# A change to a kernel

A Trainium2 kernel in raw Bass. Each change is traced through the code before it is run; then its result is given, and at the end why.

## The inputs

From the reference program:

~~~python
kernel_name = 'mk_seq_preln_d1_jaxref_r4_6cd3c4'
_drawn_inputs = setup_inputs
def setup_inputs(seed: int=0):
    np.random.seed(seed)
    _w = jnp.asarray
    def _L0_attn_setup():
        import jax, jax.numpy as jnp
        import numpy as np
        D_MODEL = 512
        N_QUERY = 4
        N_HEAD = 8
        D_HEAD = D_MODEL // (N_QUERY * N_HEAD)
        D_KV = D_HEAD * N_HEAD
        BATCH, SEQ = (2, 512)
        key = jax.random.key(seed)
        ks = jax.random.split(key, 5)
        w_scale = 1.0 / np.sqrt(D_MODEL).astype(np.float32)
        x = jax.random.normal(ks[0], (BATCH, SEQ, D_MODEL), jnp.float32)
        Wq = jax.random.normal(ks[1], (D_MODEL, D_MODEL), jnp.float32) * w_scale
        Wk = jax.random.normal(ks[2], (D_KV, D_MODEL), jnp.float32) * w_scale
        Wv = jax.random.normal(ks[3], (D_KV, D_MODEL), jnp.float32) * w_scale
        memory = jax.random.normal(ks[4], (D_KV, D_KV), jnp.float32) * 0.02
        memory_norm = jnp.ones((D_KV, 1), jnp.float32)
        memory_weight = jnp.ones((1,), jnp.float32)
        return dict(x=x, Wq=Wq, Wk=Wk, Wv=Wv, memory=memory, memory_norm=memory_norm, memory_weight=memory_weight)
    _L0_attn_in = _L0_attn_setup()
    def _L0_ffn_setup():
        import jax, jax.numpy as jnp
        import numpy as np
        _FP8_DTYPE = jnp.float8_e4m3fn
        _FP8_MAX = 448.0
        key = jax.random.key(seed)
        k_x, k_w = jax.random.split(key)
        B, S, IN, OUT = (2, 2048, 512, 512)
        x = jax.random.normal(k_x, (B, S, IN), dtype=jnp.float32)
        w_f32 = jax.random.normal(k_w, (OUT, IN), dtype=jnp.float32) * 0.02
        weight = w_f32.astype(_FP8_DTYPE)
        weight_scale = jnp.asarray(1.5, dtype=jnp.float32)
        input_scale = jnp.asarray(0.75, dtype=jnp.bfloat16)
        return {'x': x, 'weight': weight, 'weight_scale': weight_scale, 'input_scale': input_scale}
    _L0_ffn_in = _L0_ffn_setup()
    _d = {'L0_attn_x': _L0_attn_in['x'], 'L0_attn_Wq': _L0_attn_in['Wq'], 'L0_attn_Wk': _L0_attn_in['Wk'], 'L0_attn_Wv': _L0_attn_in['Wv'], 'L0_attn_memory': _L0_attn_in['memory'], 'L0_attn_memory_norm': _L0_attn_in['memory_norm'], 'L0_attn_memory_weight': _L0_attn_in['memory_weight'], 'L0_ffn_weight': _L0_ffn_in['weight'], 'L0_ffn_weight_scale': _L0_ffn_in['weight_scale'], 'L0_ffn_input_scale': _L0_ffn_in['input_scale']}
    _x0 = _d['L0_attn_x']
    _d['L0_attn_x'] = jax.random.normal(jax.random.fold_in(jax.random.key(seed), 1), (2, 2048, 512), dtype=_x0.dtype)
    del _x0
    return _d
def setup_inputs(seed=0):
    import zlib
    import numpy as np
    out = dict(_drawn_inputs(seed))
    spreads = {'L0_attn_memory_norm': (1.0, 0.2)}
    factors = {'L0_attn_Wk': 2.805, 'L0_attn_Wv': 2.705}
    for name, (base, spread) in spreads.items():
        noise = np.random.default_rng([zlib.crc32(name.encode()), seed]).standard_normal(out[name].shape)
        drawn = base * np.exp(spread * noise) if base else spread * noise
        out[name] = jnp.asarray(drawn.astype(out[name].dtype))
    for name, factor in factors.items():
        out[name] = (out[name] * factor).astype(out[name].dtype)
    return out
~~~

## The kernel

This version passes the check below. Parts that the changes do not touch are left out, as marked.

~~~python
import math
from contextlib import ExitStack
import concourse.bass as bass
import numpy as np
from concourse import mybir
from concourse.alu_op_type import AluOpType as ALU
F32 = mybir.dt.float32
BF16 = mybir.dt.bfloat16
F32R = mybir.dt.float32r
I32 = mybir.dt.int32
U8 = mybir.dt.uint8
ACT = mybir.ActivationFunctionType
AX = mybir.AxisListType
P = 128
BATCH, SEQ, DM = 2, 2048, 512
HEADS, QG, DH = 8, 4, 16
KV = HEADS * DH
CH = 512
CPB = SEQ // CH
NG = BATCH * CPB
TPC = CH // P
KT = DM // P
NT = NG * TPC
ST = SEQ // P
VW = 32
SPLIT = 3
NORM_COPIES = VW // HEADS
Q_PART = (0, 0, 0, 1, 1, 2)
K_PART = (0, 1, 2, 0, 1, 0)
TERMS = len(Q_PART)
ROWS = TERMS * DH
QK_LOADS = TERMS + SPLIT
HEAD_LOADS = QK_LOADS + 2
AUG = ROWS + SPLIT
SCALE = DH ** -0.5
LN_EPS = 1e-5
FP8_MAX = 448.0
ONE_FREE, TWO_FREE, THREE_FREE = 1, 2, 3
EARLY_UNITS = 2
SIXTEEN_FREE = 16
WARM_UP_TURNS = 20
LATE = 2
SLOTS = 3
LATE_TILE = ST - 1
RING = 3
LATE_AT = (5, 7)
UNIT_TILE = [0, 0, LATE_TILE] + [j for j in range(1, LATE_TILE) for _ in range(2)]
UNIT_HALF = [0, 1, 0] + [h for j in range(1, LATE_TILE) for h in range(2)]
UNITS = len(UNIT_TILE)
LAST_UNIT = {j: u for u, j in enumerate(UNIT_TILE)}
WEIGH_AT = {LAST_UNIT[j] + SLOTS: j for j in range(LATE_TILE)}
WEIGH_LATE_AT = (6, 24)
assert LATE_TILE % RING == 0
LAST_HEAD = NG * HEADS - 1
TILE_UNITS = ST // 2
LAST_UNITS = TPC * TILE_UNITS
LAST_RING = 2 * RING
LAST_PRODUCT_AT = (5, 6, 7, 8)
PREFETCH_FROM = CPB + 1
EXP_UNIT = 4 * math.log(2)
LOWEST = -126 / 4
ROUND = 1.5 * 2.0 ** 21 + 127 / 4
LATE_STEPS = 7
LEADING = 1.35546875
LEADING_BITS = -2 ** 31 + int((LEADING - 1) * 2 ** 23)
POWER = (-0.7377522587776184, 2.045482635498047, -2.835566759109497, 2.6208724975585938, -1.8281514644622803)
GUARD_MARGIN = 1.02
GUARD_LIMIT = 130.0 / (EXP_UNIT * GUARD_MARGIN)
GUARD_OFFSET = 3.0 / EXP_UNIT
GUARD_STEPS = 10
DECODE_STEPS = 8
FLOAT8_STEPS = 6
FFN_PRODUCT_AT = (10, 14, 18, 22)
MEMORY_AT = (12, 26)
WEIGHT_PAIR = KT - 1
WEIGHT_TURN_AT = (22, 24, 26, 28)
def attention_ffn(nc, x, Wq, Wk, Wv, memory, memory_norm, memory_weight, weight, weight_scale, input_scale, out,
# ... lines 78 to 80 left out
    sigma_kept = nc.dram_tensor("sigma_kept", (NG * QG, P, CH), F32, kind="Internal").ap()
    with ExitStack() as ctx:
        def sb(name, shape, dt):
            return ctx.enter_context(nc.sbuf_tensor(name, shape, dt))
        def sem(name):
            return ctx.enter_context(nc.semaphore(name))
        ps = ctx.enter_context(nc.psum_tensor("ps", [P, 8, 512], F32))
        resid = sb("resid", [P, NT, DM], F32)
        ident = sb("ident", [P, P], F32)
        ident_bf = sb("ident_bf", [P, P], BF16)
        head_ones = sb("head_ones", [P, P], BF16)
# ... lines 92 to 157 left out
        gm_parts = gm_space[:, 2 * P:2 * P + SPLIT * P].rearrange("p (i s) -> p i s", i=SPLIT)
        tp = [ps[:, i, :] for i in (0, 1)]
        pj = [ps[:, i, :] for i in (2, 3, 5, 6)]
        vp = ps[:, 4, :]
        n2 = ps[:, 7, :]
        k_norm = (vp[:, 0:1], n2[:, 0:1])
        ranges_turned = n2[0:1, P:P + BATCH * P].rearrange("p (b s) -> p b s", b=BATCH)
        sc = [ps[:, 2 * i:2 * i + 2, :] for i in range(SLOTS)]
        acc = [ps[:, i, :] for i in (6, 7)]
        v_bank = [vp] * (NG - 2) + [tp[1], vp]
        am = acc[1][:, 0:2 * (KV + 1)].rearrange("p (b c) -> p b c", b=2)
        ffn_ps = acc[0]
        weight_tp = acc[0][:, 0:CH // 2].bitcast(BF16)
        last_ffn_tp = [ps[:, i, 0:CH // 2].bitcast(BF16) for i in range(2)]
        last_ffn = [ps[:, 2 + t, :] for t in range(TPC)]
        x_loaded = [sem(f"x_loaded{i}") for i in range(2)]
        x_tile_loaded = [sem(f"x_tile_loaded{t}") for t in range(TPC)]
# ... lines 175 to 244 left out
        pv_done = sem("pv_done")
        acc_read = sem("acc_read")
# ... lines 247 to 263 left out
            def load_x(c, par):
                sp.dma_start(resid[:, bass.ds(c * TPC, TPC), :], x_tiles[:, bass.ds(c * TPC, TPC), :])\
                    .then_inc(x_loaded[par], 16)
# ... lines 267 to 323 left out
            def store_v(c, par):
                sp.wait_ge(v_tile_ready, c + 1 + ONE_FREE)
                sp.dma_start(v_dst(c), v_tiles[:, par, :, :, :].rearrange("p h t w -> p h (t w)")).then_inc(v_stored[par], 16)
            def store_guard(b):
                sp.wait_ge(guard_rows_ready, (b + 1) * SPLIT)
                for c in range(b * CPB, (b + 1) * CPB):
                    for i in range(SPLIT):
                        sp.dma_start(guard[c * HEADS:(c + 1) * HEADS, i, :].rearrange("h (o s) -> o h s", o=QG),
                                     guard_rows[0:P:NORM_COPIES, i, :])\
                            .then_inc(guard_stored, 16)
            def prefetch(o):
                if o < 2:
                    load_qk(o, 0, o, o, operands_loaded[o])
                elif o == 2:
                    for h in range(2):
                        load_guard(h, h, operands_loaded[h])
                elif o == 3:
                    for h in range(2):
                        load_v(0, h, h)
            def v_dst(c):
                return v_aug[bass.ds(c, 1), :, :, :].rearrange("a h p w -> p (a h) w")
            def load_qk(n, g, h, par, done):
                for r in range(TERMS):
                    sp.dma_start(q_st[r * DH:r * DH + DH, par, :],
                                 q_aug[bass.ds(n, 1), Q_PART[r] * DH:Q_PART[r] * DH + DH, :].rearrange("a r s -> (a r) s"))\
                        .then_inc(done, 16)
                b4 = (g // CPB) * CPB
                first = 0
                for rows in (SPLIT * DH, 2 * DH, DH):
                    sp.dma_start(k_st[first:first + rows, par, :].rearrange("r (c s) -> r c s", c=CPB), k_src(b4, h, rows))\
                        .then_inc(done, 16)
                    first += rows
            def k_src(b4, h, rows):
                return k_aug[bass.ds(b4 * HEADS, CPB * HEADS), 0:rows, :]\
                    .rearrange("(c h) r s -> h r c s", c=CPB)[h, :, :, :]
            def load_sigma(i):
                sp.dma_start(sigma_st, sigma_kept[bass.ds(i, 1), :, :].rearrange("a p s -> (a p) s")).then_inc(sigma_loaded, 16)
            def load_v(g, h, par):
                sp.dma_start(v_st[:, par, :, :].rearrange("p (c t) w -> p c (t w)", c=CPB), v_src((g // CPB) * CPB, h))\
                    .then_inc(operands_loaded[par], 16)
            def v_src(b4, h):
                return v_aug[bass.ds(b4, CPB), h, :, :].rearrange("c p w -> p c w")
            def load_guard(n, par, done):
                sp.dma_start(q_st[ROWS:AUG, par, :], guard[bass.ds(n, 1), :, :].rearrange("a i s -> (a i) s"))\
                    .then_inc(done, 16)
# ... lines 369 to 398 left out
            def load_block(g, h):
                n = g * HEADS + h
                par = h % 2
                sp.wait_ge(pv_done, (n - 1) * ST)
                load_qk(n, g, h, par, operands_loaded[par])
                load_v(g, h, par)
                load_guard(n, par, operands_loaded[par])
                if par == 0:
                    load_sigma(g * QG + h // 2)
            for h in range(2, HEADS):
                load_block(0, h)
            def store_chunk(g):
                sp.wait_ge(y_ready, (g + 1) * TPC + ONE_FREE)
                sp.dma_start(out_tiles[:, bass.ds(g * TPC, TPC), :], y_out[:, :, :]).then_inc(y_stored, 16)
            def turn_tile(tile):
                sp.wait_ge(xq_ready, tile + 1)
                sp.wait_ge(y_ready, tile + ONE_FREE)
                sp.sem_inc(turn_begun, 1)
                for k in range(KT):
                    sp.dma_start(xqT[:, k, :], xq_now[:, k * P:k * P + P], transpose=True).then_inc(xqT_loaded, 16)
# ... lines 419 to 435 left out
        def _(pool_e):
            pool_e.memset(ident[:, :], 0.0).then_inc(zeros_set, 1)
            pool_e.memset(ident_bf[:, :], 0.0).then_inc(zeros_set, 1)
            pool_e.memset(head_ones[:, :], 1.0).then_inc(zeros_set, 1)
            pool_e.wait_ge(zeros_set, 3)
            for m in (ident, ident_bf):
                pool_e.affine_select(out=m[:, :], in_=m[:, :], compare_op=ALU.not_equal, fill=1.0, base=0,
                                     pattern=[[-1, P]], channel_multiplier=1).then_inc(consts_set, 1)
# ... lines 444 to 458 left out
            def rstd_of(c, par):
                pool_e.wait_ge(moments_ready, c + 1)
                pool_e.tensor_tensor(var_eps[:, :], moments[:, par, :, 1], eps[:, :], ALU.add)\
                    .then_inc(eps_added, 1)
                pool_e.wait_ge(eps_added, c + 1)
                pool_e.tensor_tensor(rstd[:, par, :], var_eps[:, :], minus_half[:, :], ALU.pow).then_inc(rstd_ready, 1)
            def bound_roots(b):
                pool_e.wait_ge(bound_in, 2 * b + 2)
                pool_e.tensor_tensor(bound[:, 4:6, b:b + 1], bound[:, 2:4, b:b + 1], half[:, 0:2].unsqueeze(2), ALU.pow)\
                    .then_inc(bound_root, 1)
# ... lines 469 to 505 left out
        def _(act):
# ... lines 507 to 516 left out
            def copy_weight(j):
                act.wait_ge(w_turned, j + 1)
                if j < KT:
                    dst, src = wqT[:, :, j * P:j * P + P], ps[:, j, :].rearrange("p (k o) -> p k o", k=KT)
                else:
                    dst, src = (wkT, wvT)[j - KT][:, :, :].rearrange("p k o -> p (k o)"), ps[:, j, :]
                act.activation(dst, src, ACT.Copy, scale=SCALE / EXP_UNIT if j == KT else 1.0).then_inc(w_copied, 1)
            for j in range(KT):
                copy_weight(j)
            def copy_xnT(c, par, ks, first=False):
                if not first:
                    act.wait_ge(v_proj_ready, c)
                for k in ks:
                    act.wait_ge(tp_ready, c * KT + k + 1)
                    act.activation(xnT[:, par, k, :], tp[k % 2], ACT.Copy).then_inc(xnT_ready, 1)
            def first_part(c, o):
                i = c * (QG + 1) + o
                act.wait_ge(proj_ready, i + 1)
                act.wait_ge(parts_stored[o], 16 * SPLIT * (c + 1))
                act.activation(parts[:, o, 0, :], pj[i % len(pj)], ACT.Copy).then_inc(part1_ready, 1)
            def exp_neg(c, o):
                i = c * QG + o
                act.activation(neg[:, o % 2, :], pj[(c * (QG + 1) + o) % len(pj)], ACT.Relu, scale=-1.0).then_inc(neg_ready, 1)
                if i >= 2:
                    act.wait_ge(sigma_ready, i - 1)
                act.wait_ge(neg_ready, i + 1)
                act.activation(epos[:, o % 2, :], neg[:, o % 2, :], ACT.Exp, scale=-1.0).then_inc(epos_ready, 1)
            def second_part(c, o):
                i = c * (QG + 1) + o
                act.wait_ge(rest_ready, i + 1)
                act.activation(parts[:, o, 1, :], pj[i % len(pj)], ACT.Copy).then_inc(part2_ready, 1)
            def square_keys(c):
                act.wait_ge(proj_ready, c * (QG + 1) + QG + 1)
                act.wait_ge(n2_ready, 2 * c)
                act.activation(k_sq[:, :], pj[(c * (QG + 1) + QG) % len(pj)], ACT.Square).then_inc(sq_ready, 1)
            def copy_v(c, par):
                act.wait_ge(v_proj_ready, c + 1 + ONE_FREE)
                act.wait_ge(v_stored[par], (c - par) * 8 + 16)
                act.wait_ge(scal, 4)
                act.activation(v_tiles[:, par, :, :, 0:DH], v_bank[c].rearrange("p (t h d) -> p h t d", t=TPC, h=HEADS),
                               ACT.Copy, scale=w_dot).then_inc(v_tile_ready, 1)
            def chunk(c, par):
                for o in range(QG + 1):
                    first_part(c, o)
                    if o < QG:
                        exp_neg(c, o)
                    if o > 0:
                        second_part(c, o - 1)
                copy_xnT(c + 1, 1 - par, range(KT // 2))
                second_part(c, QG)
                if c < NG - 2:
                    copy_v(c, par)
                copy_xnT(c + 1, 1 - par, range(KT // 2, KT))
            def last_chunk(c, par):
                for o in range(QG + 1):
                    if o == QG:
                        square_keys(c)
                    first_part(c, o)
                    if o < QG:
                        exp_neg(c, o)
                    if o > 0:
                        second_part(c, o - 1)
                copy_v(c - 1, 1 - par)
                second_part(c, QG)
                copy_v(c, par)
# ... lines 582 to 609 left out
        def _(pe):
            pe.sem_inc(v_proj_ready, ONE_FREE)
            pe.wait_ge(consts_set, 6)
            for i in range(WARM_UP_TURNS):
                pe.transpose(n2[:, 0:P], ident[:, :], ident[:, :])
            def turn_weight(j):
                pe.wait_ge(wq_loaded[j] if j < KT else wkv_loaded, 16 if j < KT else 32)
                for k in range(KT):
                    src = wq_raw[:, j, k * P:k * P + P] if j < KT else wkv_raw[:, j - KT, k * P:k * P + P]
                    last = pe.transpose(ps[:, j, k * P:k * P + P], src, ident[:, :])
                last.then_inc(w_turned, 1)
            for j in range(KT):
                turn_weight(j)
            def turn_xn(c, ks):
                pe.wait_ge(xn_ready, c + 1)
                for k in ks:
                    pe.wait_ge(xnT_ready, c * KT + k + 1)
                    for t in range(TPC):
                        last = pe.transpose(tp[k % 2][:, t * P:t * P + P], xn[:, t, k * P:k * P + P], ident[:, :])
                    last.then_inc(tp_ready, 1)
            def query_norms(c):
                pe.wait_ge(sq_ready, c * (QG + 1) + QG)
                pe.wait_ge(n2_used, 2 * c + 1)
                for o in range(QG):
                    rows = slice(VW * o, VW * o + VW)
                    last = pe.matmul(n2[rows, :], head_ones[:, rows], q_sq[:, o, :], start=True, stop=True,
                                     tile_position=(0, VW * o))
                last.then_inc(n2_ready, 1)
            def key_norms(c):
                pe.wait_ge(sq_ready, c * (QG + 1) + QG + 1)
                pe.wait_ge(n2_used, 2 * c + 2)
                pe.matmul(n2, head_ones_r[:, :], k_sq[:, :], start=True, stop=True).then_inc(n2_ready, 1)
            def mean_key_norm(b):
                pe.wait_ge(k_mean_ready, b + 1)
                pe.matmul(k_norm[b], head_ones[:, :], k_mean_sq[:, b:b + 1], start=True, stop=True).then_inc(k_mean_norm, 1)
            def project(c, par, o, ks):
                i = c * (QG + 1) + o
                for k in ks:
                    if o == 0:
                        pe.wait_ge(xnT_ready, c * KT + k + 1 + TWO_FREE)
                    w = wqT[:, k, o * P:o * P + P] if o < QG else wkT[:, k, :]
                    last = pe.matmul(pj[i % len(pj)], w, xnT[:, par, k, :], start=(k == 0), stop=(k == KT - 1))
                if KT - 1 in ks:
                    last.then_inc(proj_ready, 1)
            def project_v(c, par, t):
                for k in range(KT):
                    last = pe.matmul(v_bank[c][:, t * P:t * P + P], xnT[:, par, k, t * P:t * P + P], wvT[:, k, :],
                                     start=(k == 0), stop=(k == KT - 1))
                if t == TPC - 1:
                    last.then_inc(v_proj_ready, 1)
# ... lines 660 to 682 left out
            def last_chunk(c, par):
# ... lines 684 to 701 left out
                for b in range(BATCH):
                    last = pe.transpose(ranges_turned[:, b, :], bound[:, 6, b:b + 1], ident[:, :])
                last.then_inc(ranges_ready, 1)
                for t in range(1, TPC):
                    project_v(c, par, t)
            pe.wait_ge(w_copied, 2)
            turn_xn(0, range(KT // 2))
            pe.wait_ge(w_copied, KT)
            for k in range(KT // 2):
                project(0, 0, 0, range(k, k + 1))
                turn_xn(0, range(KT // 2 + k, KT // 2 + k + 1))
            project(0, 0, 0, range(KT // 2, KT))
            for j in (KT, KT + 1):
                turn_weight(j)
            for c in range(NG - 1):
                chunk(c, c % 2, first_guard=c == CPB)
            last_chunk(NG - 1, (NG - 1) % 2)
            def strip(dst, par, j, q):
                for c in range(P // VW):
                    keys = j * P + c * VW
                    last = pe.matmul(dst[VW * c:VW * c + VW, :], k_st[0:AUG, par, keys:keys + VW],
                                     q_st[0:AUG, par, q * CH:q * CH + CH], start=True, stop=True)
                return last
            def unit_scores(unit, par, j, half_u):
                for x in range(2):
                    last = strip(sc[unit % SLOTS][:, x, :], par, j, 2 * half_u + x)
                return last
            def score_early_units():
                for u in range(EARLY_UNITS):
                    unit_scores(u, 0, UNIT_TILE[u], UNIT_HALF[u]).then_inc(early_scores, 1)
            pe.wait_ge(key_ones_loaded, 16)
            pe.wait_ge(operands_loaded[0], 16 * HEAD_LOADS)
            pe.wait_ge(v_tile_ready, NG)
            pe.wait_ge(part3_ready, NG * (QG + 1) - 2)
            score_early_units()
            pe.wait_ge(wide_ready, 1)
            bound_too_wide = pe.value_load(wide[0:1, 0:1], min_val=0, max_val=1)
            with pe.If(bound_too_wide):
                pe.wait_ge(v_tile_ready, NG + ONE_FREE)
                pe.wait_ge(part3_ready, NG * (QG + 1))
                with pe.Fori(0, NG * HEADS) as n:
                    pe.wait_ge(gm_loaded, n * (16 * QK_LOADS) + 16 * QK_LOADS)
                    for u in range(QG * TPC):
                        pe.wait_ge(gm_scores_used, n * (QG * TPC) + u + ONE_FREE)
                        for c4 in range(CPB):
                            last = pe.matmul(ps[:, c4, :], q_st[0:ROWS, 0, u * P:u * P + P],
                                             k_st[0:ROWS, 0, c4 * CH:c4 * CH + CH], start=True, stop=True)
                        last.then_inc(gm_scores, 1)
                    pe.wait_ge(gm_scores_used, n * (QG * TPC) + QG * TPC + ONE_FREE)
                    pe.transpose(ps[0:QG * TPC, 6, 0:P], row_max[:, :], ident[:, :]).then_inc(gm_turned, 1)
                pe.wait_ge(gm_loaded, 16 * QK_LOADS * (NG * HEADS + 1) + 32)
                score_early_units()
                pe.wait_ge(early_scores, 2 * EARLY_UNITS)
            for u in range(EARLY_UNITS):
                pe.wait_ge(early_scores, u + 1)
                pe.sem_inc(scores_ready, 1)
            pe.wait_ge(v_tile_ready, NG + ONE_FREE)
            pe.wait_ge(part3_ready, NG * (QG + 1))
            def scores(n, par, u):
                unit = n * UNITS + u
                if unit < EARLY_UNITS:
                    return
                pe.wait_ge(probs_ready, unit - SLOTS + 1 + THREE_FREE)
                unit_scores(unit, par, UNIT_TILE[u], UNIT_HALF[u]).then_inc(scores_ready, 1)
            def late_strip(n, par, d):
                if d == 0:
                    pe.wait_ge(acc_read, n + TWO_FREE)
                else:
                    pe.wait_ge(late_taken, n * LATE + 1)
                strip(acc[1 - par], par, LATE_TILE, 2 + d).then_inc(late_scores, 1)
            def weigh(n, par, j, held, places, first, last_tile):
                by_place = held.rearrange("p (i c s) -> p c i s", c=P // VW, s=VW)
                for c in range(P // VW):
                    last = pe.matmul(acc[par][VW * c:VW * c + VW, :].rearrange("v (i s) -> v i s", s=VW)[:, places, :],
                                     v_st[:, par, j, :], by_place[:, c, places, :], start=first, stop=last_tile)
                return last
            def weigh_v(n, par, j):
                weigh(n, par, j, probs[:, j % RING, :], slice(0, QG * TPC), j == 0, j == LATE_TILE - 1).then_inc(pv_done, 1)
            def weigh_late(n, par, half_t):
                middle = QG * TPC // 2
                if half_t == 0:
                    weigh(n, par, LATE_TILE, late_probs, slice(0, middle), False, False)
                else:
                    pe.wait_ge(late_ready, n + 1)
                    weigh(n, par, LATE_TILE, late_probs, slice(middle, 2 * middle), False, False).then_inc(pv_done, 1)
            def ffn_product(tile, n, k):
                if k == 0:
                    if n < LAST_HEAD:
                        pe.wait_ge(late_taken, n * LATE + LATE)
                    else:
                        pe.wait_ge(acc_read, n + TWO_FREE)
                    pe.wait_ge(xqT_loaded, (tile + 1) * 16 * KT + SIXTEEN_FREE)
                for c in range(P // VW):
                    last = pe.matmul(ffn_ps[VW * c:VW * c + VW, :], xqT[:, k, VW * c:VW * c + VW], wT_ffn[:, k, :],
                                     start=(k == 0), stop=(k == KT - 1))
                if k == KT - 1:
                    last.then_inc(ffn_ready, 1)
            def memory_products(i, half_q):
                if half_q == 0:
                    if i == 0:
                        pe.wait_ge(scal, 4)
                    pe.wait_ge(sigma_loaded, i * 16 + 16)
                    pe.wait_ge(late_taken, 2 * i * LATE + LATE)
                else:
                    pe.wait_ge(am_used, i * 2 + 1 + ONE_FREE)
                for t in range(2):
                    for c in range(P // VW):
                        tokens = (2 * half_q + t) * P + c * VW
                        last = pe.matmul(am[VW * c:VW * c + VW, t, :], sigma_st[:, tokens:tokens + VW], mem_aug[:, :],
                                         start=True, stop=True)
                last.then_inc(am_ready, 1)
            def turn_ffn_weight(k, n):
                if k == 0:
                    pe.wait_ge(late_taken, n * LATE + LATE)
                    pe.wait_ge(dec, KT * DECODE_STEPS)
                else:
                    pe.wait_ge(wf_copied, k)
                for a in range(KT):
                    last = pe.transpose(weight_tp[:, a * P:a * P + P], w_val[:, a, k * P:k * P + P], ident_bf[:, :])
                last.then_inc(wf_turned, 1)
            def head(n):
                par, trip = n % 2, n // 2
                ffn = trip - HEADS // 2
                pe.wait_ge(operands_loaded[par], (trip + 1) * 16 * HEAD_LOADS)
                for u in range(UNITS):
                    scores(n, par, u)
                    if u == SLOTS:
                        pe.wait_ge(acc_read, n + 1)
                        if par == 1:
                            pe.wait_ge(am_used, trip * 2 + 2 + ONE_FREE)
                        elif trip == WEIGHT_PAIR + 1:
                            pe.wait_ge(wf_copied, KT)
                        elif ffn > 0:
                            pe.wait_ge(y_ready, ffn + ONE_FREE)
                    if u in WEIGH_AT:
                        weigh_v(n, par, WEIGH_AT[u])
                    elif u + UNITS in WEIGH_AT and n > 0:
                        weigh_v(n - 1, 1 - par, WEIGH_AT[u + UNITS])
                    if u in LATE_AT:
                        late_strip(n, par, LATE_AT.index(u))
                    if u in WEIGH_LATE_AT:
                        weigh_late(n, par, WEIGH_LATE_AT.index(u))
                    if par == 0:
                        if u in MEMORY_AT:
                            memory_products(trip, MEMORY_AT.index(u))
                    elif ffn >= 0:
                        if u in FFN_PRODUCT_AT:
                            ffn_product(ffn, n, FFN_PRODUCT_AT.index(u))
                    elif trip == WEIGHT_PAIR and u in WEIGHT_TURN_AT:
                        turn_ffn_weight(WEIGHT_TURN_AT.index(u), n)
            def last_scores(v):
                unit = LAST_HEAD * UNITS + v
                t, pair = divmod(v, TILE_UNITS)
                by_tile = q_st[0:AUG, 1, :].rearrange("r (q t s) -> r t q s", q=QG, t=TPC)[:, t, :, :]
                pe.wait_ge(probs_ready, unit - SLOTS + 1 + THREE_FREE)
                for x in range(2):
                    for c in range(P // VW):
                        keys = (2 * pair + x) * P + c * VW
                        last = pe.matmul(sc[unit % SLOTS][VW * c:VW * c + VW, x, :], k_st[0:AUG, 1, keys:keys + VW], by_tile,
                                         start=True, stop=True)
                last.then_inc(scores_ready, 1)
            def last_weigh(v):
                t, pair = divmod(v, TILE_UNITS)
                by_place = last_probs[:, v % LAST_RING, :, :, :].rearrange("p x q (c s) -> p x c q s", c=P // VW)
                if pair == 0:
                    if t == 0:
                        pe.wait_ge(acc_read, LAST_HEAD + 1)
                        pe.wait_ge(am_used, LAST_HEAD // 2 * 2 + 2 + ONE_FREE)
                    elif t == 1:
                        pe.wait_ge(y_ready, (NG - 1) * TPC + ONE_FREE)
                    else:
                        pe.wait_ge(acc_read, LAST_HEAD + t - 1 + TWO_FREE)
                for x in range(2):
                    for c in range(P // VW):
                        last = pe.matmul(acc[1 - t % 2][VW * c:VW * c + VW, 0:QG * VW].rearrange("v (q s) -> v q s", q=QG),
                                         v_st[:, 1, 2 * pair + x, :], by_place[:, x, c, :, :],
                                         start=(pair == 0 and x == 0), stop=(pair == TILE_UNITS - 1 and x == 1))
                last.then_inc(pv_done, 1)
            for n in range(LAST_HEAD):
                head(n)
            pe.wait_ge(operands_loaded[1], (LAST_HEAD // 2 + 1) * 16 * HEAD_LOADS)
            for v in range(LAST_UNITS):
                last_scores(v)
                if v + UNITS in WEIGH_AT:
                    weigh_v(LAST_HEAD - 1, 0, WEIGH_AT[v + UNITS])
                if v >= SLOTS:
                    last_weigh(v - SLOTS)
                if v in LAST_PRODUCT_AT:
                    ffn_product((NG - 1) * TPC - 1, LAST_HEAD, LAST_PRODUCT_AT.index(v))
            for v in range(LAST_UNITS - SLOTS, LAST_UNITS):
                pe.wait_ge(probs_ready, LAST_HEAD * UNITS + v + 1 + THREE_FREE)
                last_weigh(v)
            def last_ffn_turn(t):
                pe.wait_ge(xq_ready, (NG - 1) * TPC + t + 1)
                if t >= 2:
                    pe.wait_ge(xqT_ready, t - 1)
                for k in range(KT):
                    last = pe.transpose(last_ffn_tp[t % 2][:, k * P:k * P + P], xq[:, t, k * P:k * P + P], ident_bf[:, :])
                last.then_inc(xq_turned, 1)
            def last_ffn_product(t):
                pe.wait_ge(xqT_ready, t + 1)
                for k in range(KT):
                    last = pe.matmul(last_ffn[t], last_xqT[:, t, k, :], wT_ffn[:, k, :], start=(k == 0), stop=(k == KT - 1))
                last.then_inc(ffn_ready, 1)
            last_ffn_turn(0)
            for t in range(1, TPC):
                last_ffn_turn(t)
                last_ffn_product(t - 1)
            last_ffn_product(TPC - 1)
        @block.vector
        def _(dve):
            dve.sem_inc(am_used, ONE_FREE)
            dve.sem_inc(acc_read, TWO_FREE)
            dve.sem_inc(n2_used, ONE_FREE)
            dve.sem_inc(gm_scores_used, ONE_FREE)
            dve.sem_inc(y_ready, ONE_FREE)
            def statistics(c):
                for t in range(TPC):
                    if c == 0:
                        dve.wait_ge(x_tile_loaded[t], 16)
                    last = dve.bn_stats(stats[:, t, :], resid[:, bass.ds(c * TPC + t, 1), :].rearrange("p a d -> p (a d)"))
                last.then_inc(stats_ready, 1)
            def mean_and_variance(par):
                for t in range(TPC):
                    last = dve.bn_aggr(moments[:, par, t, :], stats[:, t, :])
                last.then_inc(moments_ready, 1)
            def normalise(c, par):
                dve.wait_ge(rstd_ready, c + 1)
                dve.wait_ge(tp_ready, c * KT)
                for t in range(TPC):
                    last = dve.tensor_scalar(xn[:, t, :], resid[:, bass.ds(c * TPC + t, 1), :].rearrange("p a d -> p (a d)"),
                                             moments[:, par, t, 0:1], rstd[:, par, t:t + 1], ALU.subtract, ALU.mult)
                last.then_inc(xn_ready, 1)
            statistics(0)
            dve.wait_ge(stats_ready, 1)
            mean_and_variance(0)
            normalise(0, 0)
            dve.wait_ge(e_neg_ready, 1)
            dve.tensor_scalar(one_plus, e_neg, 1.0, None, ALU.add).then_inc(scal, 1)
            dve.wait_ge(scal, 1)
            dve.reciprocal(w_mem, one_plus).then_inc(scal, 1)
            dve.wait_ge(scal, 2)
            dve.tensor_scalar(w_dot, w_mem, -1.0, 1.0, ALU.mult, ALU.add).then_inc(scal, 1)
            dve.tensor_scalar(mem_aug[:, 0:KV], mem_aug[:, 0:KV], w_mem, None, ALU.mult).then_inc(scal, 1)
            dve.tensor_copy(s_col, s_raw[:, :]).then_inc(scal, 1)
            dve.wait_ge(scal, 5)
            dve.reciprocal(inv_s, s_col).then_inc(scal, 1)
            dve.tensor_tensor(sw, s_col, ws_col, ALU.mult).then_inc(scal, 1)
            def last_part(c, o):
                i = c * (QG + 1) + o
                dve.wait_ge(part2_ready, i + 1)
                dve.tensor_tensor(parts[:, o, 2, :], pj[i % len(pj)], parts[:, o, 1, :], ALU.subtract).then_inc(part3_ready, 1)
            def largest_norm(c, of_keys):
                dve.wait_ge(n2_ready, 2 * c + of_keys + 1)
                dve.tensor_reduce(norm2[:, c:c + 1, of_keys], n2, AX.X, ALU.max).then_inc(n2_used, 1)
            def decode_weight(a):
                first = a * DECODE_STEPS
                mag, sign, twice = tile_work
                if a == 0:
                    dve.wait_ge(w8_loaded, 16)
                    for o in range(QG + 1):
                        dve.wait_ge(parts_stored[o], 16 * SPLIT * (NG + 1))
                dve.tensor_copy(mag, w8[:, a, :].bitcast(U8)).then_inc(dec, 1)
                dve.wait_ge(dec, first + 1)
                dve.tensor_scalar(sign, mag, 128.0, 128.0, ALU.is_ge, ALU.mult).then_inc(dec, 1)
                dve.wait_ge(dec, first + 2)
                dve.tensor_tensor(mag, mag, sign, ALU.subtract).then_inc(dec, 1)
                dve.wait_ge(dec, first + 3)
                dve.tensor_scalar(mag.bitcast(I32), mag, 960.0, 2.0 ** 20, ALU.add, ALU.mult).then_inc(dec, 1)
                dve.wait_ge(dec, first + 4)
                dve.tensor_scalar(twice, mag, 2.0, -2.0 ** -6, ALU.mult, ALU.add).then_inc(dec, 1)
                dve.wait_ge(dec, first + 5)
                dve.tensor_tensor(mag, mag, twice, ALU.min).then_inc(dec, 1)
                dve.tensor_scalar(sign, sign, -2.0 / 128.0, 1.0, ALU.mult, ALU.add).then_inc(dec, 1)
                dve.wait_ge(dec, first + 7)
                dve.tensor_tensor(w_val[:, a, :], mag, sign, ALU.mult).then_inc(dec, 1)
            def guard_sums(b):
                dve.wait_ge(n2_used, (b + 1) * CPB * 2 + ONE_FREE)
                dve.wait_ge(keys_summed, (b + 1) * CPB)
                chunks, step = slice(b * CPB, (b + 1) * CPB), b * GUARD_STEPS
                dve.tensor_reduce(k_total[:, b:b + 1], k_sum[:, chunks], AX.X, ALU.add).then_inc(gd, 1)
                dve.tensor_reduce(bound[:, 0, b:b + 1], norm2[:, chunks, 0], AX.X, ALU.max).then_inc(gd, 1)
                dve.tensor_reduce(bound[:, 1, b:b + 1], norm2[:, chunks, 1], AX.X, ALU.max).then_inc(gd, 1)
                dve.wait_ge(gd, step + 1)
                dve.scalar_tensor_tensor(k_mean_sq[:, b:b + 1], k_total[:, b:b + 1], 1.0 / SEQ ** 2, k_total[:, b:b + 1],
                                         ALU.mult, ALU.mult).then_inc(k_mean_ready, 1)
                dve.wait_ge(gd, step + 3)
                dve.tensor_tensor(bound[:, 2, b:b + 1], bound[:, 0, b:b + 1], bound[:, 1, b:b + 1], ALU.mult).then_inc(bound_in, 1)
            def guard_products(b):
                dve.wait_ge(k_mean_norm, b + 1)
                dve.tensor_tensor(bound[:, 3, b:b + 1], bound[:, 0, b:b + 1], k_norm[b], ALU.mult).then_inc(bound_in, 1)
            def guard_range(b):
                dve.wait_ge(bound_root, b + 1)
                dve.tensor_tensor(bound[:, 6, b:b + 1], bound[:, 4, b:b + 1], bound[:, 5, b:b + 1], ALU.add).then_inc(range_ready, 1)
            def guard_value(b):
                step = b * GUARD_STEPS + 3
                dve.tensor_tensor(bound[:, 7, b:b + 1], bound[:, 4, b:b + 1], bound[:, 5, b:b + 1], ALU.subtract).then_inc(gd, 1)
                dve.wait_ge(gd, step + 1)
                dve.tensor_scalar(bound[:, 8, b:b + 1], bound[:, 7, b:b + 1], -GUARD_MARGIN / 2, GUARD_OFFSET, ALU.mult, ALU.add)\
                    .then_inc(gd, 1)
                dve.wait_ge(gd, step + 2)
                dve.tensor_copy(guard_bf[:, b, 0:1], bound[:, 8, b:b + 1]).then_inc(gd, 1)
                dve.wait_ge(gd, step + 3)
                dve.tensor_tensor(guard_rest[:, b:b + 1], bound[:, 8, b:b + 1], guard_bf[:, b, 0:1], ALU.subtract).then_inc(gd, 1)
                dve.wait_ge(gd, step + 4)
                dve.tensor_copy(guard_bf[:, b, 1:2], guard_rest[:, b:b + 1]).then_inc(gd, 1)
                dve.wait_ge(gd, step + 5)
                dve.tensor_tensor(guard_bf[:, b, 2:3], guard_rest[:, b:b + 1], guard_bf[:, b, 1:2], ALU.subtract).then_inc(gd, 1)
                dve.wait_ge(gd, step + 6)
                dve.tensor_copy(guard_parts[:, b, :], guard_bf[:, b, :]).then_inc(gd, 1)
            def fill_guard_rows(b):
                dve.wait_ge(gd, (b + 1) * GUARD_STEPS)
                if b == 0:
                    dve.wait_ge(ones_set, 2)
                else:
                    dve.wait_ge(guard_stored, 16 * CPB * SPLIT)
                for i in range(SPLIT):
                    dve.tensor_scalar(guard_rows[:, i, :], ones_row[:, :], guard_parts[:, b, i:i + 1], None, ALU.mult)\
                        .then_inc(guard_rows_ready, 1)
            def add_sigma(c, o):
                dve.wait_ge(epos_ready, c * QG + o + 1)
                dve.wait_ge(sigma_stored[o], 16 * (c + 1))
                dve.scalar_tensor_tensor(sigma[:, o, :], epos[:, o % 2, :], -1.0, pj[(c * (QG + 1) + o) % len(pj)],
                                         ALU.add, ALU.max).then_inc(sigma_ready, 1)
            def sum_keys(c):
                i = c * (QG + 1) + QG
                dve.wait_ge(part1_ready, i + 1)
                dve.tensor_reduce(k_sum[:, c:c + 1], pj[i % len(pj)], AX.X, ALU.add).then_inc(keys_summed, 1)
            def rest(c, o):
                i = c * (QG + 1) + o
                here = pj[i % len(pj)]
                dve.wait_ge(part1_ready, i + 1)
                dve.tensor_tensor(here, here, parts[:, o, 0, :], ALU.subtract).then_inc(rest_ready, 1)
            def chunk(c, par, first_guard=False):
                for o in range(QG + 1):
                    if o < QG:
                        add_sigma(c, o)
                    else:
                        sum_keys(c)
                    rest(c, o)
                    if o >= 1:
                        last_part(c, o - 1)
                    elif c > 0:
                        largest_norm(c - 1, 1)
                    if o == 1:
                        dve.wait_ge(stats_ready, c + 2)
                        mean_and_variance(1 - par)
                    if first_guard:
                        if o == 0:
                            guard_sums(0)
                        elif o == 1:
                            guard_products(0)
                        elif o == 3:
                            guard_range(0)
                            guard_value(0)
                            fill_guard_rows(0)
                    if o == 2:
                        normalise(c + 1, 1 - par)
                last_part(c, QG)
                largest_norm(c, 0)
                if c + 2 < NG:
                    dve.wait_ge(x_loaded[par], (c - par) * 8 + 32)
                    statistics(c + 2)
            def last_chunk(c):
                for o in range(QG):
                    add_sigma(c, o)
                    rest(c, o)
                    if o >= 1:
                        last_part(c, o - 1)
                    else:
                        largest_norm(c - 1, 1)
                largest_norm(c, 0)
                largest_norm(c, 1)
                sum_keys(c)
                guard_sums(1)
                guard_products(1)
                rest(c, QG)
                guard_range(1)
            dve.wait_ge(x_loaded[1], 16)
            statistics(1)
            for c in range(NG - 1):
                chunk(c, c % 2, first_guard=c == CPB)
            last_chunk(NG - 1)
            dve.wait_ge(ranges_ready, 1)
            dve.tensor_reduce(widest[0:1, :], ranges_turned, AX.XY, ALU.max).then_inc(widest_ready, 1)
            dve.wait_ge(widest_ready, 1)
            dve.tensor_scalar(wide[0:1, :], widest[0:1, :], GUARD_LIMIT, None, ALU.is_gt).then_inc(wide_ready, 1)
            guard_value(1)
            last_part(NG - 1, QG - 1)
            last_part(NG - 1, QG)
            fill_guard_rows(1)
            dve.wait_ge(wide_ready, 1)
            bound_too_wide = dve.value_load(wide[0:1, 0:1], min_val=0, max_val=1)
            with dve.If(bound_too_wide):
                with dve.Fori(0, NG * HEADS) as n:
                    for u in range(QG * TPC):
                        dve.wait_ge(gm_scores, n * (QG * TPC) + u + 1)
                        dve.tensor_reduce(row_max[:, u:u + 1], ps[:, 0:CPB, :], AX.XY, ALU.max).then_inc(gm_scores_used, 1)
                    dve.wait_ge(gm_turned, n + 1)
                    turned = ps[0:QG * TPC, 6, 0:P]
                    dve.tensor_scalar(gm_parts[:, 0, :], turned, -1.0, None, ALU.mult).then_inc(gm_step, 1)
                    dve.wait_ge(gm_step, n * 3 + 1)
                    dve.scalar_tensor_tensor(gm_rest[:, :], turned, -1.0, gm_parts[:, 0, :], ALU.mult, ALU.subtract)\
                        .then_inc(gm_step, 1)
                    dve.wait_ge(gm_step, n * 3 + 2)
                    dve.tensor_copy(gm_parts[:, 1, :], gm_rest[:, :]).then_inc(gm_step, 1)
                    dve.wait_ge(gm_step, n * 3 + 3)
                    dve.tensor_tensor(gm_parts[:, 2, :], gm_rest[:, :], gm_parts[:, 1, :], ALU.subtract).then_inc(gm_split, 1)
                dve.wait_ge(gm_stored, 16 * (NG * HEADS + 1))
# ... lines 1111 to 1128 left out
            def add_head(n, par, g, h):
                dve.wait_ge(pv_done, n * ST + ST)
                dve.transpose(by_token[:, :, :, :].rearrange("p q t v -> p (q t v)"), acc[par]).then_inc(acc_read, 1)
                dve.wait_ge(acc_read, n + 1 + TWO_FREE)
                dve.reciprocal(rden[:, :, :], by_token[:, :, :, DH]).then_inc(rden_ready, 1)
                dve.wait_ge(rden_ready, n + 1)
                dve.tensor_tensor(head_out[:, :, :, :], by_token[:, :, :, 0:DH],
                                  rden[:, :, :].unsqueeze(3).to_broadcast([P, QG, TPC, DH]), ALU.mult)\
                    .then_inc(head_out_ready, 1)
                dve.wait_ge(head_out_ready, n + 1)
                cols = resid[:, bass.ds(g * TPC, TPC), :].rearrange("p t (q f) -> p q t f", q=QG)[:, :, :, bass.ds(h * DH, DH)]
                dve.tensor_tensor(cols, cols, head_out[:, :, :, :], ALU.add)
# ... lines 1141 to 1153 left out
            def tile_moments(i):
                dve.drain()
                dve.bn_stats(stats[:, 0, :], resid[:, bass.ds(i, 1), :].rearrange("p a d -> p (a d)"))
                dve.drain()
                dve.bn_aggr(moments[:, 0, 0, :], stats[:, 0, :]).then_inc(f_moments, 1)
# ... lines 1159 to 1177 left out
            def ffn_out(g, t):
                dve.wait_ge(ffn_ready, g * TPC + t + 1)
                dve.wait_ge(y_stored, g * 16 + 16)
                dve.scalar_tensor_tensor(y_out[:, bass.ds(t, 1), :].rearrange("p a d -> p (a d)"), ffn_ps, sw,
                                         resid[:, bass.ds(g * TPC + t, 1), :].rearrange("p a d -> p (a d)"),
                                         ALU.mult, ALU.add).then_inc(y_ready, 1)
            def add_memory(g, q, half_q):
                i = (g * QG + q) * 2 + half_q
                dve.wait_ge(am_ready, i + 1)
                dve.reciprocal(rnorm[:, :], am[:, :, KV]).then_inc(rnorm_ready, 1)
                dve.wait_ge(rnorm_ready, i + 1)
                for t in range(2):
                    row = resid[:, bass.ds(g * TPC + 2 * half_q + t, 1), bass.ds(q * KV, KV)].rearrange("p a d -> p (a d)")
                    last = dve.scalar_tensor_tensor(row, am[:, t, 0:KV], rnorm[:, t:t + 1], row, ALU.mult, ALU.add)
                last.then_inc(am_used, 1)
            def copy_ffn_weight():
                for k in range(KT):
                    dve.wait_ge(wf_turned, k + 1)
                    dve.tensor_copy(wT_ffn[:, k, :], weight_tp).then_inc(wf_copied, 1)
# ... lines 1197 to 1206 left out
            def first_of_pair(g, hp):
                late_exps(g * HEADS + 2 * hp, 0)
                add_memory(g, hp, 0)
                tile_moments((g - 1) * TPC + hp)
                round_to_float8((g - 1) * TPC + hp, xq_now[:, :])
                add_memory(g, hp, 1)
                add_head(g * HEADS + 2 * hp, 0, g, 2 * hp)
            def second_of_pair(g, hp):
                late_exps(g * HEADS + 2 * hp + 1, 1)
                ffn_out(g - 1, hp)
                add_head(g * HEADS + 2 * hp + 1, 1, g, 2 * hp + 1)
# ... lines 1218 to 1228 left out
            def last_out(t):
                dve.wait_ge(ffn_ready, (NG - 1) * TPC + t + 1)
                if t == 0:
                    dve.wait_ge(y_stored, 16 * NG)
                dve.scalar_tensor_tensor(y_out[:, t, :], last_ffn[t], sw, resid[:, NT - TPC + t, :], ALU.mult, ALU.add)\
                    .then_inc(y_ready, 1)
            for t in range(TPC):
# ... lines 1236 to 1242 left out
def kernel(L0_attn_x, L0_attn_Wq, L0_attn_Wk, L0_attn_Wv, L0_attn_memory, L0_attn_memory_norm, L0_attn_memory_weight,
# ... lines 1244 to 1259 left out
    aps = [nc.dram_tensor(f"in_{name}", a.shape, mybir.dt.from_np(a.dtype), kind="ExternalInput").ap()
           for name, a in inputs.items()]
    out = nc.dram_tensor("out", (BATCH * SEQ, DM), F32, kind="ExternalOutput").ap()
    q_aug = nc.dram_tensor("q_aug", (NG * HEADS, ROWS, QG * CH), BF16, kind="Internal").ap()
    k_aug = nc.dram_tensor("k_aug", (NG * HEADS, ROWS, CH), BF16, kind="Internal").ap()
    v_aug = nc.dram_tensor("v_aug", (NG, HEADS, P, TPC * VW), F32, kind="Internal").ap()
    guard = nc.dram_tensor("guard", (NG * HEADS, SPLIT, QG * CH), BF16, kind="Internal").ap()
# ... lines 1267 to 1270 left out
~~~

## The check

Each version is built for the chip and then run in the instruction-level simulator with its race detector on. The run must end, and the outputs must be finite and agree with the reference within bounds. A version can fail by a data race, a semaphore race, a deadlock, NaN or inf, wrong values, a read of memory that it has not written, or a refusal by the build. The simulator fills memory that was never written with NaN and refuses most reads of bytes that still belong to an earlier tile.

## Change 1, to the kernel above

~~~diff
--- before.py
+++ after.py
@@ -904,9 +904,13 @@
                     last = pe.matmul(last_ffn[t], last_xqT[:, t, k, :], wT_ffn[:, k, :], start=(k == 0), stop=(k == KT - 1))
                 last.then_inc(ffn_ready, 1)
             last_ffn_turn(0)
-            for t in range(1, TPC):
+            for t in range(1, TPC - 1):
                 last_ffn_turn(t)
                 last_ffn_product(t - 1)
+            last_ffn_product(TPC - 2)
+            for i in range(WARM_UP_TURNS):
+                pe.transpose(ps[:, 6, 0:P], ident[:, :], ident[:, :])
+            last_ffn_turn(TPC - 1)
             last_ffn_product(TPC - 1)
         @block.vector
         def _(dve):
~~~

### Trace

1. The diff has one hunk, at the tail of the PE queue. The loop becomes `range(1, TPC - 1)`, so it runs t = 1, 2. Then come `last_ffn_product(TPC - 2)`, 20 new `pe.transpose(ps[:, 6, 0:P], ident, ident)`, `last_ffn_turn(3)` and `last_ffn_product(3)`. It touches PSUM bank 6 (columns 0 to 127, all partitions), banks 0, 1 and 4, and the waits on `xq_ready` and `xqT_ready`. No semaphore increment is added.

2. PE order before: turn0, turn1, product0, turn2, product1, turn3, product2, product3. After: turn0, turn1, product0, turn2, product1, product2, 20 transposes, turn3, product3. Every turn and product still runs once, so `xq_turned` and `ffn_ready` each still gain 4.

3. Can the move hang? `last_ffn_product(2)` waits `xqT_ready` >= 3, which needs the copies of tiles 0, 1 and 2; turn2 has been issued by then. Turn3 waits `xq_ready` >= 28+3+1 = 32 and `xqT_ready` >= 2. Neither printed wait needs turn3 to precede product2, so no cycle appears in the printed lines.

4. Operand legality: `ident` is F32 [128,128] in SBUF, the output is F32 in PSUM, and 128 columns are 512 bytes of one 2 KiB bank. The start-up `pe.transpose(n2[:, 0:P], ident, ident)` has the same form. `ident` was written by Pool, and `pe.wait_ge(consts_set, 6)` precedes all this. The operands are legal.

5. Who owns bank 6? `acc = [ps[:, i, :] for i in (6, 7)]` makes it `acc[0]`; `ffn_ps` and `weight_tp` are views of it too. `last_weigh` writes `acc[1 - t % 2]`: t=0 bank 7, t=1 bank 6, t=2 bank 7, t=3 bank 6. It uses columns `0:QG * VW` = 0:128, exactly the range of the new transposes. Bank 6 therefore holds the last token tile's attention sums when the tail begins.

6. Are the PE writes among themselves safe? All `last_weigh` calls, up to v = 31, precede `last_ffn_turn(0)` in the PE queue. The Trainium skill's TensorE page states that matmuls start and complete in program order, so the transposes land after the sums. That closes PE against PE, but it also means that the transposes overwrite the sums.

7. Who reads those sums? The tile's consumer must wait on the final `pv_done` and then read bank 6; `add_last_tile` is partly left out. Its shape is visible in `add_head` (`dve.transpose(..., acc[par]).then_inc(acc_read, 1)`) and in the PE wait `acc_read, LAST_HEAD + t - 1 + TWO_FREE`, which is how PE protects a bank's reuse. At t=3 that wait asks for LAST_HEAD + 4, covering the read of tile 1 in bank 6. Releasing tile 3 would need LAST_HEAD + 4 + TWO_FREE.

8. Does any PE wait before the new transposes imply tile 3's read? The latest are `xq_ready` >= 31 in turn2 and `xqT_ready` >= 3 in product2. Both concern tiles 0 to 2. `xq_ready` 31 is met once tile 2 is quantised, and the copy to `last_xqT` of tile 2 depends on turn2. Tile 3's bank read belongs to the work behind `xq_ready` = 32, and the only wait on 32 is in `last_ffn_turn(3)`, which now stands after the transposes. In the old order no PE write to bank 6 followed, so none was needed.

9. Could left-out code order it anyway? If `xqT_ready` were raised by DVE with tile 3's accumulator read earlier in that queue, product2's wait could cover it. The copier and lines 1236 to 1242 are left out, so that is not settled; no printed line supplies the edge.

10. Other bank 6 uses: `ffn_product` for tile 27 finishes at v = 8, and its reader `ffn_out` is covered by `y_ready` >= 28 + ONE_FREE in `last_weigh` at t=1. Products 0 to 3 write banks 2 to 5, and turns write banks 0 and 1. Turn3 reuses bank 1 after `xqT_ready` >= 2, the copy of tile 1. These close.

11. Weighing: the 20 writes to bank 6 and the vector read of tile 3's sums in the same bank and columns have no ordering edge in the printed code. The PSUM page of the Trainium skill says that bank sharing between engines must be semaphore-guarded, and that a collision is raised as an error. On a late read the values would also be wrong, but the unordered pair is met first. The forecast is a data race on bank 6, with some doubt from the omitted vector and scalar lines.

Verdict before the run: it fails with a data race (chance of passing: 12 in 100).

### Result

The version failed with a data race.

~~~text
PsumBankConflict: PSUM bank conflict (core 0): PE WRITE(ps) and the earlier DVE READ(ps) both use PSUM bank 6, partitions 0-31, and nothing orders them: the earlier instruction is DVE instruction #1705 and engine PE is only synchronized with DVE instructions through #1704.
Prior Instruction I-32992 : DVE StreamTranspose wait:S[pv_done]>=1040 out=[dt.float32@by_token_set+384:[[512, 128], [1, 128]]] in=[dt.float32@ps_set+3072:[[4096, 128], [1, 128]]]  update:S[acc_read]++1
Current Instruction I-31336 :  PE Matmult out=[dt.float32@ps_set+3072:[[4096, 128], [1, 128]]] in=[dt.float32@ident_set:[[128, 128], [1, 128]], dt.float32@ident_set:[[128, 128], [1, 128]]] start_tensor_calc=True stop_tensor_calc=True is_transpose=True tile_size=(128, 128) tile_position=(0, 0) 
~~~

## Trying a fix

Steps 8 and 11 found this: `ps_set+3072` is bank 6 (6 × 512), DVE #1705 is tile 3's `StreamTranspose`, and PE knows only #1704. The warm-up needs a free bank; bank 5, `last_ffn[TPC - 1]`, is one, and needs no wait that would delay it.

~~~diff
--- before.py
+++ after.py
@@ -910,5 +910,5 @@
             last_ffn_product(TPC - 2)
             for i in range(WARM_UP_TURNS):
-                pe.transpose(ps[:, 6, 0:P], ident[:, :], ident[:, :])
+                pe.transpose(last_ffn[TPC - 1][:, 0:P], ident[:, :], ident[:, :])
             last_ffn_turn(TPC - 1)
             last_ffn_product(TPC - 1)
~~~

Bank 5 last held scores, and PE waits on `probs_ready` for every last unit before the tail, so its readers are done. `last_ffn_product(TPC - 1)` later overwrites the bank with `start=True` in the same queue, before its `ffn_ready` increment. No count or space changes. The remaining risk is a left-out user of bank 5, or left-out work that needs turn 3 before product 2; both look unlikely. Chance of passing: 93 in 100.

The patched version passed the check.

The run confirms that the turns and products in their new order pass with the warm-up in bank 5; the patched version was not run on a chip. The patch cures the fault and keeps the 20 transposes and the order of the change, giving up nothing of it. A wait for `acc_read` >= LAST_HEAD + 4 + TWO_FREE before the transposes would mend it too, but would hold them until the last tile's read.

## Why change 1 failed

The rule that decides the case is that accesses of two engines to one PSUM bank and quadrant must be ordered; it stands in the Trainium skill's PSUM page. Before the change no PE write to bank 6 followed the last `last_weigh`, so the last read needed no guard. That page says that an overlap raises `PSUM_COLLISION` and mostly corrupts the read, so the result on a chip can be wrong (not run there).

The trace in hindsight. The forecast was right. Steps 5, 7 and 8 decided it and hold: bank 6 keeps tile 3's sums, and no printed PE wait before the transposes covers their reader. Step 1 lists bank 0, but the two calls that change order, `last_ffn_product(2)` and `last_ffn_turn(3)`, write banks 4 and 1, which does not matter here. Step 7 calls `add_last_tile` partly left out, but no printed line shows that name or the last tile's read; only the message shows the read. Step 8 rested partly on left-out lines, and step 9 left open whether those lines supplied an edge; the message settles that they do not. The pass of the patched version bears out step 3 as well: the moved calls bring no hang.

To carry over. When PE work that writes PSUM is added, find the other engines' earlier accesses to that bank and quadrant, and check that a PE wait placed before the new work covers them, or use a bank where that holds already; a wait that the following real work makes comes too late.
